# A change to a kernel

A Trainium2 kernel in raw Bass for eight cores. Each change is traced through the code before it is run; then its result is given, and at the end why.

## The inputs

From the reference program:

~~~python
kernel_name = 'mk_audio_tower_d1_tok_audfeat512_r4_d1e34b'
~~~

The reference program's inputs, by name, type and shape, before any split over the cores:

~~~text
x: float32 [32, 256, 23]
L0_tok_W: float32 [128, 115]
L0_tok_b: float32 [128]
L0_tok_gamma: float32 [128]
L0_tok_beta: float32 [128]
L0_attn_W_dq: float32 [128, 64]
L0_attn_W_uq: float32 [64, 128]
L0_attn_W_qr: float32 [64, 16]
L0_attn_W_dkv: float32 [128, 85]
L0_attn_W_ukv: float32 [85, 256]
L0_attn_W_kr: float32 [128, 16]
L0_attn_W_o: float32 [128, 128]
L0_attn_q_ln_g: float32 [64]
L0_attn_q_ln_b: float32 [64]
L0_attn_kv_ln_g: float32 [85]
L0_attn_kv_ln_b: float32 [85]
L0_ffn_gw1: float32 [128, 64]
L0_ffn_gb1: float32 [64]
L0_ffn_gw2: float32 [64, 8]
L0_ffn_gb2: float32 [8]
L0_ffn_we1: float32 [8, 128, 256]
L0_ffn_be1: float32 [8, 256]
L0_ffn_we2: float32 [8, 256, 128]
L0_ffn_be2: float32 [8, 128]
~~~

## The kernel

This version passes the check below. Parts that the changes do not touch are left out, as marked.

~~~python
from contextlib import ExitStack
import numpy as np
import concourse.bass as bass
from concourse import mybir
F32 = mybir.dt.float32
F32R = mybir.dt.float32r
BF16 = mybir.dt.bfloat16
ALU = mybir.AluOpType
ACT = mybir.ActivationFunctionType
AX = mybir.AxisListType
CORES = 8
B_ALL, T_IN, D_IN = 32, 256, 23
B = B_ALL // CORES
CTX = 5
T = T_IN - (CTX - 1)
TILE = T // 2
K_IN = CTX * D_IN
K_PAD = 120
D = 128
N_TOK = B * T
CH = 2 * T
N_CH = N_TOK // CH
CONV_CH = B_ALL * T // CH
CT = CH // TILE
HEADS, DH, R = 8, 16, 2
DQ = DH + R
Q_PROJ, KV_PROJ = D // 2, 2 * D // 3
ROT = HEADS * R
EXPERTS, HID = 8, 256
EPS = 1e-5
SCALE = float(1.0 / np.sqrt(np.float32(DQ)))
STACK = 3 * DQ
SLOT = 64
PROJ_W = 3 * D + 4 * ROT
STAT_W = D + Q_PROJ + KV_PROJ + 1
FRAME_PARTS = (1, 1, 2, 3, 3, 3, 3)
RING = 3
FOLD = 10
W_PIECES = 8
UNITS = N_CH * EXPERTS
ACTS = 8
WIDE = 256
GROUPS = ((0, 1), (1, B))
WARM = (8, 5, 8, 3, 8, 11, 6, 8, 8, 4)
PREPARED = 10
PACK = (("wdq", D, Q_PROJ), ("wdkv", D, KV_PROJ + 1), ("wkr", D, 2 * ROT), ("wo_t", D, D), ("eye", 128, 128),
        ("centre", D, D), ("wq_raw", Q_PROJ, D + 2 * ROT), ("wk_raw", KV_PROJ, 2 * D), ("q_gb", Q_PROJ, 2),
        ("kv_gb", KV_PROJ, 2))
FFN_PACK = (("be1", D, 2 * EXPERTS), ("be2", D, EXPERTS), ("gw1", D, 64), ("gb1", 64, 1), ("gw2", 65, EXPERTS))
TOKEN_PACK = (("trig", TILE, 2 * 4 * ROT), ("rank", TILE, EXPERTS))
R_EXP, R_DIFF, R_END = 2, 13, 24
def width(pack):
    return sum(cols for _, _, cols in pack)
def columns(tile, pack):
    views, at = {}, 0
    for name, rows, cols in pack:
        views[name] = tile[0:rows, at:at + cols]
        at += cols
    return views
def wait(eng, sem, value):
    if value > 0:
        eng.wait_ge(sem, value)
def build(nc, A, out):
    ctx = ExitStack()
    with ctx:
        def sb(name, shape, dt=F32, where=ctx):
            return where.enter_context(nc.sbuf_tensor(name, shape, dt))
        def sem(name):
            return ctx.enter_context(nc.semaphore(name))
# ... lines 70 to 90 left out
        warm = sb("warm", [TILE, 2])
        cell = sb("cell", [128, 2])
        held = sb("held", [1, 2])
        eye_r = sb("eye_r", [TILE, TILE], F32R)
# ... lines 95 to 103 left out
        sums = sb("sums", [TILE, 3, 2 * B])
# ... lines 105 to 137 left out
            def cb(name, shape, dt=F32):
                return sb(name, shape, dt, conv_mem)
# ... lines 140 to 143 left out
            squares = sb("squares", [TILE, 2 * B, STAT_W], where=square_mem)
# ... lines 145 to 154 left out
        W, F, K = columns(pack, PACK), columns(ffn_pack, FFN_PACK), columns(token_pack, TOKEN_PACK)
# ... lines 156 to 162 left out
        ps = ctx.enter_context(nc.psum_tensor("ps", [128, 8, 512], F32))
        def bank(k, rows, cols, at=0):
            return ps[0:rows, k, at:at + cols]
        def spread_bank(n):
            return BC + (n % 2 if n > EXPERTS else 0)
        TR = 0
        Y = (0, 4, 0, 0)
        S, P, M0, M1 = 2, 4, 6, 7
        G = (0, 1)
        BC, UP = 0, 2
        def score_bank(b, k):
            return TR if (b, k) == (B - 1, 1) else S
        def max_bank(b):
            return TR + 1 if b == B - 1 else S
        def score_t_bank(b, k):
            return S if (b, k) in ((B - 2, 2), (B - 1, 1)) else P
        DOWN = (6, 7)
        OUT = ((M0, 0), (M0, 0), (M1, 256), (M1, 256))
# ... lines 181 to 194 left out
        s_frames = [sem(f"s_frames{k}") for k in range(len(FRAME_PARTS))]
        s_m_dma, s_out = (s_m_dma0, s_m_dma1), (s_out0, s_out1)
        def relu_out(c):
            return relu_own[:, c * CH:c * CH + CH] if c < N_CH else relu_other[c % RING][:, :]
        def group_tiles(g):
            return slice(2 * GROUPS[g][0], 2 * GROUPS[g][1])
        def group(x, g):
            return x[:, GROUPS[g][0] * T:GROUPS[g][1] * T]
        def chunk(x, c):
            return x[:, c * CH:c * CH + CH]
        block = ctx.enter_context(nc.Block())
        @block.sync
        def _(sp):
# ... lines 208 to 234 left out
        def _(pool):
            pool.memset(held[:, :], 0.0)
            pool.memset(cell[:, 0:1], 0.0).then_inc(s_cell, 1)
            pool.memset(cell[:, 1:2], 1.0).then_inc(s_cell, 1)
            pool.memset(ones[:, :], 1.0).then_inc(s_pool_c, 1)
            pool.wait_ge(s_pool_c, 1)
# ... lines 241 to 254 left out
                def step(ins):
                    nonlocal done
                    done += 1
                    ins.then_inc(s_prepared, 1)
                    pool.wait_ge(s_prepared, done)
# ... lines 260 to 272 left out
            def split_weights(k):
                if k == 0:
                    pool.wait_ge(s_raw1, 16)
                n = EXPERTS * HID // W_PIECES
                cols = slice(k * n, k * n + n)
                pool.tensor_copy(w1_hi[:, cols], w1_raw[:, cols]).then_inc(s_wsplit, 1)
                pool.wait_ge(s_wsplit, 2 * k + 1)
                pool.tensor_tensor(w1_lo[:, cols], w1_raw[:, cols], w1_hi[:, cols].bitcast(F32), ALU.subtract)\
                    .then_inc(s_wsplit, 1)
            def rotate(b):
                q = b % 2
                pool.wait_ge(s_scaled, 2 * b + 2)
                ra = rope[q][:, :, :, :, :].rearrange("p t s a r -> p (t s a r)")
                pool.tensor_tensor(ra, ra, trig, ALU.mult).then_inc(s_pool, 1)
                pool.wait_ge(s_pool, b + 1)
                rr = rope[q][:, :, :, :, :].rearrange("p t s a (h r) -> p (t s) a h r", r=R)
                pool.tensor_tensor(x_tok[q][:, :, :, :, DH:].rearrange("p t s h r -> p (t s) h r"),
                                   rr[:, :, 0], rr[:, :, 1], ALU.add).then_inc(s_rope, 1)
            def causal(b, parts):
                p = b % 2
                for k in parts:
                    units, t = ((2, p1[p][:, :, :, :]), (4, p0[p][:, 0:2, :, 0:TILE]), (6, p0[p][:, 2:4, :, 0:TILE]))[k]
                    wait(pool, s_masked, 3 * b + k)
                    pool.wait_ge(s_exp, 6 * b + units)
                    pool.tensor_tensor(held[:, 0:1], held[:, 1:2], held[:, 1:2], ALU.mult)
                    v = t.rearrange("p a b q -> p (a b) q")
                    pool.affine_select(out=v, in_=v, compare_op=ALU.is_ge, fill=0.0, base=0,
                                       pattern=[[0, v.shape[1]], [1, TILE]], channel_multiplier=-1)\
                        .then_inc(s_masked, 1)
            def gate_power(c):
                pool.wait_ge(s_var2, c + 1)
                pool.tensor_tensor(st2[:, 1, :], st2[:, 3, :], half4[:, :], ALU.pow).then_inc(s_pow, 1)
# ... lines 305 to 340 left out
        def _(act):
# ... lines 342 to 358 left out
            act.wait_ge(s_fold, 2)
            act.activation(stat_hi[:, :], bank(4, D, STAT_W), ACT.Identity).then_inc(s_fold_hi, 1)
            act.wait_ge(s_fold, 3)
            act.activation(proj_hi[:, :], bank(5, D, PROJ_W), ACT.Identity).then_inc(s_fold_hi, 1)
            act.wait_ge(s_bn, CONV_CH + 1)
            act.activation(vecs[:, 10:11], vecs[:, 3:4], ACT.Sqrt).then_inc(s_root, 1)
            act.wait_ge(s_bn, CONV_CH + 2)
            for g in range(len(GROUPS)):
                act.activation(group(hs_hi, g), group(relu_own, g), ACT.Identity, scale=vecs[:, 8:9],
                               bias=vecs[:, 9:10]).then_inc(s_hs_hi, 1)
            def square(g):
                act.wait_ge(s_stat, g + 1)
                tiles = group_tiles(g)
                act.activation(squares[:, tiles, :], ps[0:TILE, tiles, 0:STAT_W], ACT.Square).then_inc(s_square, 1)
            def token_root(g):
                act.wait_ge(s_varis, g + 1)
                tiles = group_tiles(g)
                act.activation(sums[:, :, tiles], varis[:, :, tiles], ACT.Sqrt).then_inc(s_root, 1)
            def slots_high(b):
                x, sl = x_tok[b % 2], slots[b % 2]
                act.wait_ge(s_rope, b + 1)
                act.wait_ge(s_x, 4 * (b + 1))
                wait(act, s_tr, 4 * (b - 1))
                if b == 0:
                    act.wait_ge(s_pool_c, 3 + 4 + B)
                act.activation(sl[:, :, :, :, 0:DQ].rearrange("p t s h d -> p (t s h) d"),
                               x[:, :, :, :, :].rearrange("p t s h d -> p (t s h) d"), ACT.Identity)\
                    .then_inc(s_slot_hi, 1)
                for side in range(2):
                    at = DQ * (1 + side)
                    act.activation(sl[:, :, side, :, at:at + DQ], x[:, :, side, :, :], ACT.Identity)\
                        .then_inc(s_slot_hi, 1)
            def move_stack(b, k):
                act.wait_ge(s_tr, 4 * b + 2 * k + 1)
                wait(act, s_st, 6 * (b - 2))
                act.activation(stack[b % 3][:, 1 - k, :, 0:TILE],
                               bank(TR, 2 * SLOT, 4 * TILE).rearrange("p (a b) -> p a b", a=4), ACT.Identity)\
                    .then_inc(s_tr_act, 1)
            def max_out(b):
                act.wait_ge(s_mt, b + 1)
                wait(act, s_m_dma[b % 2], 32 * (b // 2))
                act.activation(neg_max_t[b % 2][:, :], bank(max_bank(b), HEADS, T), ACT.Identity).then_inc(s_mt_out, 1)
            def exp(b, u):
                half, k = u % 2, u // 2
                act.wait_ge(s_st, 6 * b + u + 1)
                if u == 0:
                    wait(act, s_pv, b - 1)
                dst = p1[b % 2][:, :, half, :] if k == 0 else p0[b % 2][:, 2 * k - 2:2 * k, half, :]
                src = bank(score_t_bank(b, k) + half, TILE, 4 * TILE if k == 0 else 2 * WIDE)\
                    .rearrange("p (a b) -> p a b", a=4 if k == 0 else 2)[:, :, 0:TILE if k == 0 else T]
                act.activation(dst, src, ACT.Exp, scale=SCALE).then_inc(s_exp, 1)
            def values_out(b):
                act.wait_ge(s_pv, b + 1)
                wait(act, s_ot, b)
                act.activation(o_sb[:, :, :], bank(M0, D, 2 * T).rearrange("p (a b) -> p a b", a=2), ACT.Identity)\
                    .then_inc(s_o_out, 1)
            def feat_out(b):
                act.wait_ge(s_nt, b + 1)
                wait(act, s_wo, b)
                act.activation(o_feat[:, :], bank(M1, D, T), ACT.Identity).then_inc(s_nt_out, 1)
            def gate_square(c):
                act.wait_ge(s_cen, c + 1)
                act.activation(sq2[:, :, :], bank(G[c], TILE, 4 * D).rearrange("p (a b) -> p a b", a=4), ACT.Square,
                               scale=float(D ** -0.5)).then_inc(s_sq2, 1)
            def gate_high(c):
                act.wait_ge(s_xt, c + 1)
                act.activation(chunk(xh, c), bank(G[c], D, CH), ACT.Identity).then_inc(s_xh, 1)
            def gate_relu(c):
                act.wait_ge(s_gate, c + 1)
                wait(act, s_logit, c)
                act.activation(gh[0:64, :], bank(G[c], 64, CH), ACT.Relu, bias=gb1).then_inc(s_gh, 1)
            def router_exp(c):
                act.wait_ge(s_router, R_END * c + R_EXP)
                act.activation(rt[0][:, :, :], rt[1][:, :, :], ACT.Exp).then_inc(s_rexp, 1)
            def router_tanh(c):
                act.wait_ge(s_router, R_END * c + R_DIFF)
                act.activation(rs[:, 4, :], rs[:, 3, :], ACT.Tanh, scale=0.5).then_inc(s_rexp, 1)
            def combine_out(c):
                act.wait_ge(s_ct, c + 1)
                act.activation(comb_t[c][:, :], bank(G[c], D, CH), ACT.Identity).then_inc(s_ct_out, 1)
            square(0)
            token_root(0)
            slots_high(0)
            square(1)
            move_stack(0, 0)
            move_stack(0, 1)
            token_root(1)
            act.activation(warm[:, 1:2], cell[0:TILE, 0:1], ACT.Exp)
            act.wait_ge(s_pick, 16)
            act.wait_ge(s_blank, 1)
            for i in range(B - 1):
                slots_high(i + 1)
                if i >= 2:
                    values_out(i - 2)
                if i == 0:
                    act.activation(pick[0:2 * EXPERTS, :, :], pick_raw[:, :, :], ACT.Identity).then_inc(s_picked, 1)
                if i >= 1:
                    exp(i - 1, 0)
                    exp(i - 1, 1)
                move_stack(i + 1, 0)
                if i >= 1:
                    exp(i - 1, 2)
                    exp(i - 1, 3)
                move_stack(i + 1, 1)
                max_out(i)
                if i >= 2:
                    feat_out(i - 2)
                if i >= 1:
                    exp(i - 1, 4)
                    exp(i - 1, 5)
            z = B - 1
            values_out(z - 2)
# ... lines 471 to 491 left out
            def gelu(n):
                e, p = n % EXPERTS, n % ACTS
                wait(act, s_down, n - ACTS + 1)
                for half in range(2):
                    act.wait_ge(s_up, 2 * n + half + 1)
                    act.activation(act_f[p][:, half, :], bank(UP + 2 * (n % 2) + half, D, CH), ACT.Gelu,
                                   bias=be1[:, 2 * e + half:2 * e + half + 1]).then_inc(s_gelu, 1)
# ... lines 499 to 521 left out
        def _(dve):
            V = nc.vector
            count = {}
            def link(ins, s=s_prep):
                count[s] = count.get(s, 0) + 1
                ins.then_inc(s, 1)
                dve.wait_ge(s, count[s])
            def newton(v, r, w, s):
                link(V.tensor_tensor(w, r, r, ALU.mult), s)
                link(V.scalar_tensor_tensor(w, w, -0.5, v, op0=ALU.mult, op1=ALU.mult), s)
                link(V.scalar_tensor_tensor(r, w, 1.5, r, op0=ALU.add, op1=ALU.mult), s)
# ... lines 533 to 539 left out
            for x in stack_mem:
                V.tensor_copy(x[:, 8 * T:], cell[:, 0:1].to_broadcast([128, WIDE - T])).then_inc(s_blank, 1)
            dve.wait_ge(s_pack, 16)
            V.tensor_reduce(vecs[:, 11:12], wdq, AX.X, ALU.add).then_inc(s_rowsum, 1)
            V.tensor_reduce(vecs[:, 13:14], wdkv[:, 0:KV_PROJ], AX.X, ALU.add).then_inc(s_rowsum, 1)
            for c in range(CONV_CH):
                dve.wait_ge(s_relu, c + 1)
                V.bn_stats(bn[:, c, :], relu_out(c)).then_inc(s_bn, 1)
                if c == FOLD + 1:
                    dve.wait_ge(s_fold, 1)
                    V.tensor_copy(yq_t[:, :], bank(6, Q_PROJ, D)).then_inc(s_fold_lo, 1)
                    V.tensor_copy(yk_t[:, :], bank(6, KV_PROJ, D, D)).then_inc(s_fold_lo, 1)
                if c == FOLD + 2:
                    V.tensor_copy(eye_r[:, :], eye[0:TILE, 0:TILE]).then_inc(s_fold_lo, 1)
            dve.wait_ge(s_bn, CONV_CH)
            link(V.bn_aggr(bn_mv[:, :], bn[:, :, :].rearrange("p a b -> p (a b)")))
# ... lines 556 to 568 left out
            link(V.scalar_tensor_tensor(w, w, -0.5, v, op0=ALU.mult, op1=ALU.mult))
            link(V.scalar_tensor_tensor(vecs[:, 8:9], w, 1.5, gr, op0=ALU.add, op1=ALU.mult))
            V.scalar_tensor_tensor(vecs[:, 9:10], vecs[:, 8:9], neg, beta, op0=ALU.mult, op1=ALU.add).then_inc(s_bn, 1)
            dve.wait_ge(s_bn, CONV_CH + 2)
            def token_sums(g):
                dve.wait_ge(s_square, g + 1)
                tiles = group_tiles(g)
                for k, (at, n) in enumerate(((0, D), (D, Q_PROJ), (D + Q_PROJ, KV_PROJ))):
                    V.tensor_reduce(sums[:, k, tiles], squares[:, tiles, at:at + n], AX.X, ALU.add).then_inc(s_prep, 1)
                count[s_prep] += 3
            def token_var(g):
                dve.wait_ge(s_prep, count[s_prep])
                tiles = group_tiles(g)
                v, w, x = varis[:, :, tiles], rwork[:, :, tiles], sums[:, :, tiles]
                link(V.tensor_scalar(v[:, 0, :], x[:, 0, :], 1.0 / D, EPS, ALU.mult, ALU.add))
                link(V.tensor_scalar(w[:, 0, :], v[:, 0, :], EPS, None, ALU.mult))
                link(V.scalar_tensor_tensor(v[:, 1, :], x[:, 1, :], 1.0 / Q_PROJ, w[:, 0, :],
                                            op0=ALU.mult, op1=ALU.add))
                V.scalar_tensor_tensor(v[:, 2, :], x[:, 2, :], 1.0 / KV_PROJ, w[:, 0, :],
                                       op0=ALU.mult, op1=ALU.add).then_inc(s_varis, 1)
            def token_rstd(g):
                dve.wait_ge(s_varis, g + 1)
                dve.wait_ge(s_root, g + 2)
                tiles = group_tiles(g)
                link(V.reciprocal(rstd[:, :, tiles], sums[:, :, tiles]))
                newton(varis[:, :, tiles], rstd[:, :, tiles], rwork[:, :, tiles], s_prep)
            def scale(b):
                q, t0 = b % 2, 2 * b
                dve.wait_ge(s_proj, b + 1)
                if b >= 2:
                    dve.wait_ge(s_slot_hi, 3 * (b - 1))
                    dve.wait_ge(s_slot_lo, 2 * (b - 1))
                y = ps[0:TILE, Y[b]:Y[b] + 2, :]
                def per_token(k, shape):
                    return rstd[:, k, t0:t0 + 2].rearrange("p (t a) -> p t a", a=1).to_broadcast(shape)
                V.tensor_tensor(rope[q][:, :, 1, :, :].rearrange("p t a r -> p t (a r)"),
                                y[:, :, 3 * D + 2 * ROT:PROJ_W], per_token(0, [TILE, 2, 2 * ROT]), ALU.mult)
                for t in range(2):
                    r_q = rstd[:, 1, t0 + t:t0 + t + 1]
                    V.scalar_tensor_tensor(rope[q][:, t, 0, :, :].rearrange("p a r -> p (a r)"),
                                           y[:, t, 3 * D:3 * D + 2 * ROT], r_q, bias_row[:, 2 * D:],
                                           op0=ALU.mult, op1=ALU.add).then_inc(s_scaled, 1)
                for t in range(2):
                    for side in range(2):
                        V.scalar_tensor_tensor(x_tok[q][:, t, side, :, 0:DH],
                                               y[:, t, side * D:side * D + D].rearrange("p (h d) -> p h d", d=DH),
                                               rstd[:, 1 + side, t0 + t:t0 + t + 1],
                                               bias_row[:, side * D:side * D + D].rearrange("p (h d) -> p h d", d=DH),
                                               op0=ALU.mult, op1=ALU.add).then_inc(s_x, 1)
                V.tensor_tensor(v_ones[b][:, :, :, 0:DH],
                                y[:, :, 2 * D:3 * D].rearrange("p t (h d) -> p t h d", d=DH),
                                rstd[:, 2, t0:t0 + 2].rearrange("p (t a b) -> p t a b", a=1, b=1)
                                .to_broadcast([TILE, 2, HEADS, DH]), ALU.mult).then_inc(s_v, 1)
            def slots_low(b):
                dve.wait_ge(s_slot_hi, 3 * b + 1)
                for side in range(2):
                    at = DQ * (2 - side)
                    V.tensor_tensor(slots[b % 2][:, :, side, :, at:at + DQ], x_tok[b % 2][:, :, side, :, :],
                                    slots[b % 2][:, :, side, :, 0:DQ].bitcast(F32), ALU.subtract).then_inc(s_slot_lo, 1)
            def move_stack(b, k):
                dve.wait_ge(s_tr, 4 * b + 2 * k + 2)
                wait(dve, s_st, 6 * (b - 2))
                V.tensor_copy(stack[b % 3][:, 1 - k, :, TILE:],
                              bank(TR + 1, 2 * SLOT, 4 * TILE).rearrange("p (a b) -> p a b", a=4)).then_inc(s_tr_dve, 1)
            def neg_maximum(b, u):
                half, k = u % 2, u // 2
                dve.wait_ge(s_score, 6 * b + u + 1)
                if u == 0:
                    wait(dve, s_mt, b - 1)
                dst = neg_max[b % 2][:, 0, half, :] if k == 0 else neg_max[b % 2][:, 1, half, 2 * k - 2:2 * k]
                src = bank(score_bank(b, k) + half, TILE, 4 * TILE if k == 0 else 2 * WIDE)\
                    .rearrange("p (a b) -> p a b", a=4 if k == 0 else 2)[:, :, 0:TILE if k == 0 else T]
                V.tensor_reduce(dst, src, AX.X, ALU.max, negate=True).then_inc(s_max, 1)
            def normalise(b):
                dve.wait_ge(s_ot, b + 1)
                wait(dve, s_nt, b)
                o = bank(M1, TILE, 512).rearrange("p (a c) -> p a c", c=32)
                V.reciprocal(o_rec[:, :, :], o[:, :, DH:DH + 1]).then_inc(s_rec, 1)
                dve.wait_ge(s_rec, b + 1)
                V.tensor_tensor(o_tok[:, :, :].rearrange("p t (a d) -> p (t a) d", d=DH), o[:, :, 0:DH],
                                o_rec[:, :, :].to_broadcast([TILE, 16, DH]), ALU.mult).then_inc(s_o_norm, 1)
            def residual(b):
                dve.wait_ge(s_wo, b + 1)
                hb = h[:, b * T:(b + 1) * T]
                V.scalar_tensor_tensor(hb, bank(OUT[b][0], D, T, OUT[b][1]), o_bias[:, :], hb, op0=ALU.add, op1=ALU.add)\
                    .then_inc(s_resid, 1)
            def gate_var(c):
                dve.wait_ge(s_sq2, c + 1)
                V.tensor_reduce(st2[:, 0, :], sq2[:, :, :], AX.X, ALU.add).then_inc(s_chain2, 1)
                dve.wait_ge(s_chain2, 4 * c + 1)
                V.tensor_scalar(st2[:, 3, :], st2[:, 0, :], EPS, None, ALU.add).then_inc(s_var2, 1)
            def gate_rstd(c):
                r, w, v = (st2[:, k, :] for k in (1, 2, 3))
                dve.wait_ge(s_pow, c + 1)
                V.tensor_tensor(w, r, r, ALU.mult).then_inc(s_chain2, 1)
                dve.wait_ge(s_chain2, 4 * c + 2)
                V.scalar_tensor_tensor(w, w, -0.5, v, op0=ALU.mult, op1=ALU.mult).then_inc(s_chain2, 1)
                dve.wait_ge(s_chain2, 4 * c + 3)
                V.scalar_tensor_tensor(r, w, 1.5, r, op0=ALU.add, op1=ALU.mult).then_inc(s_chain2, 1)
            def gate_norm(c):
                dve.wait_ge(s_chain2, 4 * c + 4)
                wait(dve, s_xt, c)
                V.tensor_tensor(xn[:, :, :], bank(G[c], TILE, 4 * D).rearrange("p (a b) -> p a b", a=4),
                                st2[:, 1, :].rearrange("p (a b) -> p a b", b=1).to_broadcast([TILE, CT, D]),
                                ALU.mult).then_inc(s_xn, 1)
            def gate_low(c):
                dve.wait_ge(s_xh, c + 1)
                V.tensor_tensor(chunk(xl, c), bank(G[c], D, CH), chunk(xh, c).bitcast(F32), ALU.subtract)\
                    .then_inc(s_xl, 1)
            def router(c, ops):
# ... lines 679 to 683 left out
                def over(v):
                    return v.rearrange("p (t a) -> p t a", a=1).to_broadcast(shape)
                def first_largest(k, v, top, sel, tmp):
                    if k == 1:
                        return V.tensor_tensor(sel, v, over(top), ALU.is_equal)
                    if k == 2:
                        return V.tensor_tensor(sel, sel, ranks, ALU.mult)
                    if k == 3:
                        return V.tensor_reduce(tmp, sel, AX.X, ALU.max)
                    return V.tensor_tensor(sel, sel, over(tmp), ALU.is_equal)
                for k in ops:
# ... lines 695 to 731 left out
                    elif k == 22:
                        wait(dve, s_ct, c)
                        op = V.tensor_copy(cat[:, :, 0:EXPERTS], t[2])
                    elif k == 23:
# ... lines 736 to 741 left out
            V.tensor_tensor(group(hs_lo, 0), group(h, 0), group(hs_hi, 0).bitcast(F32), ALU.subtract)\
                .then_inc(s_hs_lo, 1)
            dve.wait_ge(s_fold_hi, 2)
            dve.wait_ge(s_fold, 4)
            V.tensor_tensor(proj_lo[:, :], bank(5, D, PROJ_W), proj_hi[:, :].bitcast(F32), ALU.subtract)\
                .then_inc(s_fold_lo, 1)
            V.tensor_copy(bias_row[:, :], bank(7, TILE, 2 * D + 2 * ROT)).then_inc(s_fold_lo, 1)
            V.tensor_copy(v_bias[:, :], bank(7, D, 1, 300)).then_inc(s_fold_lo, 1)
            token_sums(0)
            token_var(0)
            token_rstd(0)
            scale(0)
            slots_low(0)
            token_sums(1)
            move_stack(0, 0)
            token_var(1)
            move_stack(0, 1)
            token_rstd(1)
            for i in range(B - 1):
                scale(i + 1)
                neg_maximum(i, 0)
                neg_maximum(i, 1)
                slots_low(i + 1)
                neg_maximum(i, 2)
                neg_maximum(i, 3)
                if i == 1:
                    dve.wait_ge(s_fold, 5)
                    V.tensor_copy(be2_hi[:, :], bank(M0, D, D, 304)).then_inc(s_be2, 1)
                    dve.wait_ge(s_be2, 2)
                    V.tensor_tensor(be2_lo[:, :], bank(M0, D, D, 304), be2_hi[:, :].bitcast(F32), ALU.subtract)\
                        .then_inc(s_be2, 1)
                    V.tensor_copy(o_bias[:, :], bank(M0, D, 1, 300)).then_inc(s_fold_lo, 1)
                    dve.wait_ge(s_fold_lo, 8)
                move_stack(i + 1, 0)
                neg_maximum(i, 4)
                neg_maximum(i, 5)
                if i >= 2:
                    normalise(i - 2)
                move_stack(i + 1, 1)
                if i >= 2:
                    residual(i - 2)
            z = B - 1
            neg_maximum(z, 0)
            neg_maximum(z, 1)
            neg_maximum(z, 2)
            normalise(z - 2)
# ... lines 788 to 797 left out
            def weigh(n):
                p = n % ACTS
                dve.wait_ge(s_gelu, 2 * n + 2)
                dve.wait_ge(s_bc, n + 1)
                share = bank(spread_bank(n), D, CH).rearrange("p (a b) -> p a b", a=1).to_broadcast([D, 2, CH])
                V.tensor_tensor(act_f[p][:, :, :], act_f[p][:, :, :], share, ALU.mult).then_inc(s_weighed, 1)
            def finish(c):
                halves = 1 + c // (N_CH - 1)
                dve.wait_ge(s_resid, B)
                dve.wait_ge(s_down, EXPERTS * (c + 1))
                for k in range(halves):
                    cols = slice(k * CH // halves, (k + 1) * CH // halves)
                    V.tensor_tensor(total[c][:, cols], bank(DOWN[c], D, CH)[:, cols], chunk(h, c)[:, cols], ALU.add)\
                        .then_inc(s_total, 1)
# ... lines 812 to 833 left out
        def _(pe):
            mm = nc.tensor.matmul
            def three(dst, w_hi, w_lo, x_hi, x_lo, first=True, last=True):
                mm(dst, w_hi, x_hi, start=first, stop=False)
                mm(dst, w_hi, x_lo, start=False, stop=False)
                return mm(dst, w_lo, x_hi, start=False, stop=last)
            def fold():
                mm(bank(4, D, D), centre, eye, start=True, stop=True)
                mm(bank(4, D, Q_PROJ, D), centre, wdq, start=True, stop=True)
                mm(bank(4, D, KV_PROJ + 1, D + Q_PROJ), centre, wdkv, start=True, stop=True)\
                    .then_inc(s_fold, 1)
                pe.wait_ge(s_fold_lo, 2)
                mm(bank(5, D, D), yq_t[:, :], wq_g[:, 0:D], start=True, stop=True)
                mm(bank(5, D, 2 * D, D), yk_t[:, :], wk_g[:, :], start=True, stop=True)
                mm(bank(5, D, 2 * ROT, 3 * D), yq_t[:, :], wq_g[:, D:], start=True, stop=True)
                mm(bank(5, D, 2 * ROT, 3 * D + 2 * ROT), centre, wkr, start=True, stop=True)\
                    .then_inc(s_fold, 1)
                pe.wait_ge(s_wide, 2)
                mm(bank(7, TILE, D), bq_wide[:, :], wq_raw[:, 0:D], start=True, stop=True)
                mm(bank(7, TILE, D, D), bkv_wide[:, :], wk_raw[:, 0:D], start=True, stop=True)
                mm(bank(7, TILE, 2 * ROT, 2 * D), bq_wide[:, :], wq_raw[:, D:], start=True, stop=True)
                mm(bank(7, D, 1, 300), wk_raw[:, D:], kv_gb[:, 1:2], start=True, stop=True).then_inc(s_fold, 1)
            def keep_warm(n, k):
                for _ in range(n):
                    mm(bank(k, 128, 512), idle[:, 0:128], idle[:, :], start=True, stop=True)
# ... lines 859 to 862 left out
            for c in range(CONV_CH):
                if c in first_of:
                    pe.wait_ge(first_of[c], 16)
                wait(pe, s_relu, c - 3)
                mm(bank(c % 4, D, CH), conv_w, chunk(frames, c), start=True, stop=True).then_inc(s_conv, 1)
                if c == FOLD:
                    pe.wait_ge(s_prepared, PREPARED)
                    mm(bank(6, Q_PROJ, D), wdq, centre, start=True, stop=True)
                    mm(bank(6, KV_PROJ, D, D), wdkv[:, 0:KV_PROJ], centre, start=True, stop=True).then_inc(s_fold, 1)
            fold()
            keep_warm(WARM[5], M0)
            def stat(g):
                pe.wait_ge((s_hs_lo, s_hs_lo1)[g], 1)
                pe.wait_ge(s_fold_lo, 4 if g == 0 else 7)
                tiles = group_tiles(g)
                for j in range(tiles.start, tiles.stop):
                    t = slice(j * TILE, (j + 1) * TILE)
                    last = three(bank(j, TILE, STAT_W), hs_hi[:, t], hs_lo[:, t], stat_hi[:, :], stat_lo[:, :])
                last.then_inc(s_stat, 1)
            def project(b):
                if b < 2:
                    pe.wait_ge(s_square, 1 + b)
                    pe.wait_ge(s_fold_lo, 7)
                else:
                    pe.wait_ge(s_tr_act, 2 * b)
                    pe.wait_ge(s_tr_dve, 2 * b)
                for t in range(2):
                    tt = slice(b * T + t * TILE, b * T + (t + 1) * TILE)
                    last = three(bank(Y[b] + t, TILE, PROJ_W), hs_hi[:, tt], hs_lo[:, tt], proj_hi[:, :], proj_lo[:, :])
                last.then_inc(s_proj, 1)
            def to_stack(b, k):
                if b >= 1:
                    pe.wait_ge(s_tr_act, 2 * b + k)
                pe.wait_ge(s_slot_hi, 3 * b + 3)
                pe.wait_ge(s_slot_lo, 2 * b + 2)
                pe.wait_ge(s_v, b + 1)
                for t in range(2):
                    wait(pe, (s_tr_act, s_tr_dve)[t], 2 * b + k)
                    for j in range(4):
                        src = slots[b % 2][:, t, 1 - k, 2 * j:2 * j + 2, :].rearrange("p h d -> p (h d)")
                        last = mm(bank(TR + t, D, TILE, j * TILE), src, eye_r[:, :], start=True, stop=True)
                    last.then_inc(s_tr, 1)
            def wide(b, half, side, m):
                at = (4 * side + m) * T
                return stack_mem[b % 3][SLOT * half:SLOT * half + SLOT, at:at + WIDE]
            def score(b, k):
                st, at = stack[b % 3], score_bank(b, k)
                if k == 0:
                    wait(pe, s_mt_out, b)
                    if b == 0:
                        pe.wait_ge(s_blank, 5)
                    pe.wait_ge(s_tr_act, 2 * b + 2)
                    pe.wait_ge(s_tr_dve, 2 * b + 2)
                if at == S:
                    wait(pe, s_max, 6 * b + (2 if b == B - 1 and k else 2 * k))
                if k == 0:
                    dst = [bank(at + half, TILE, 4 * TILE).rearrange("p (a b) -> p a b", a=4) for half in range(2)]
                    for j in range(4):
                        for half in range(2):
                            rows = slice(SLOT * half, SLOT * half + SLOT)
                            mm(dst[half][:, j], st[rows, 0, j, 0:TILE], st[rows, 1, j, 0:TILE],
                               start=j == 0, stop=False, skip_group_check=True)
                    for half in range(2):
                        mm(dst[half], eye_bf, mask, start=False, stop=True, skip_group_check=True).then_inc(s_score, 1)
                else:
                    dst = [bank(at + half, TILE, 2 * WIDE).rearrange("p (a b) -> p a b", a=2) for half in range(2)]
                    for j in range(2):
                        m = 2 * k - 2 + j
                        for half in range(2):
                            mm(dst[half][:, j], st[SLOT * half:SLOT * half + SLOT, 0, m, TILE:], wide(b, half, 1, m),
                               start=j == 0, stop=False, skip_group_check=True)
                    for half in range(2):
                        mm(dst[half][:, :, TILE:T], eye_bf, mask[:, 0:2, :], start=False, stop=True,
                           skip_group_check=True).then_inc(s_score, 1)
            def score_t(b, k, warm_up=0):
                st, at = stack[b % 3], score_t_bank(b, k)
                if k == 0:
                    pe.wait_ge(s_v, 2)
                if (b, k) == (B - 2, 2):
                    pe.wait_ge(s_max, 6 * B)
                else:
                    wait(pe, s_exp, {(B - 1, 0): 6 * b - 2, (B - 1, 1): 6 * b, (B - 1, 2): 6 * b + 2}
                         .get((b, k), 6 * b + 2 * k))
                keep_warm(warm_up, at)
                if k == 0:
                    pe.wait_ge(s_m_dma[b % 2], 32 * (b // 2 + 1))
                for j in range(4 if k == 0 else 2):
                    m = j if k == 0 else 2 * k - 2 + j
                    for half in range(2):
                        rows = slice(SLOT * half, SLOT * half + SLOT)
                        if k == 0:
                            last = mm(bank(at + half, TILE, TILE, j * TILE), st[rows, 1, j, TILE:], st[rows, 0, j, TILE:],
                                      start=True, stop=True)
                        else:
                            last = mm(bank(at + half, TILE, WIDE, j * WIDE), st[rows, 1, m, 0:TILE], wide(b, half, 0, m),
                                      start=True, stop=True)
                        if j == (3 if k == 0 else 1):
                            last.then_inc(s_st, 1)
            def max_t(b):
                pe.wait_ge(s_max, 6 * b + 6)
                for t in range(2):
                    last = nc.tensor.transpose(bank(max_bank(b), HEADS, TILE, t * TILE),
                                               neg_max[b % 2][:, t, :, :].rearrange("p a b -> p (a b)"),
                                               eye[0:TILE, 0:TILE])
                last.then_inc(s_mt, 1)
            def values(b):
                q = b % 2
                wait(pe, s_o_out if b and OUT[b - 1][0] == M1 else s_resid, b)
                if b == 0:
                    pe.wait_ge(s_fold_lo, 8)
                pe.wait_ge(s_masked, 3 * b + 3)
                pe.wait_ge(s_v, b + 1)
                o = bank(M0, D, 2 * T).rearrange("p (g t) -> p g t", g=2)
                for g in range(2):
                    for j in range(4):
                        mm(o[32 * j:32 * j + 32, g], v_ones[b][:, 0, 4 * g + j, :], p0[q][:, j, g, :],
                           start=g == 0, stop=False, skip_group_check=True)
                    for j in range(4):
                        last = mm(o[32 * j:32 * j + 32, g, TILE:], v_ones[b][:, 1, 4 * g + j, :],
                                  p1[q][:, j, g, :], start=False, stop=True, skip_group_check=True)
                last.then_inc(s_pv, 1)
            def values_t(b):
                wait(pe, s_resid if b and OUT[b - 1][0] == M1 else s_nt_out, b)
                pe.wait_ge(s_o_out, b + 1)
                for t in range(2):
                    for g in range(2):
                        last = nc.tensor.transpose(bank(M1, TILE, D, (2 * t + g) * D),
                                                   o_sb[:, g, t * TILE:t * TILE + TILE], eye)
                last.then_inc(s_ot, 1)
            def normed_t(b):
                pe.wait_ge(s_o_norm, b + 1)
                for t in range(2):
                    last = nc.tensor.transpose(bank(M1, D, TILE, t * TILE), o_tok[:, t, :], eye[0:TILE, 0:TILE])
                last.then_inc(s_nt, 1)
            def output(b):
                pe.wait_ge(s_nt_out, b + 1)
                mm(bank(OUT[b][0], D, T, OUT[b][1]), wo_t, o_feat[:, :], start=True, stop=True).then_inc(s_wo, 1)
            def gate_centre(c):
                pe.wait_ge(s_resid, 2 * c + 2)
                if c == 0:
                    pe.wait_ge(s_max, 6 * B - 2)
                for j in range(CT):
                    t = slice(c * CH + j * TILE, c * CH + (j + 1) * TILE)
                    last = mm(bank(G[c], TILE, D, j * D), h[:, t], centre, start=True, stop=True)
                last.then_inc(s_cen, 1)
            def gate_t(c):
                pe.wait_ge(s_xn, c + 1)
                for j in range(CT):
                    last = nc.tensor.transpose(bank(G[c], D, TILE, j * TILE), xn[:, j, :], eye[0:TILE, 0:TILE])
                last.then_inc(s_xt, 1)
            def gate(c):
                pe.wait_ge(s_xl, c + 1)
                if c == 0:
                    pe.wait_ge(s_gsplit, 2)
                three(bank(G[c], 64, CH), gw1_hi[:, :], gw1_lo[:, :], chunk(xh, c), chunk(xl, c)).then_inc(s_gate, 1)
            def logits(c):
                pe.wait_ge(s_gh, c + 1)
                for j in range(CT):
                    last = mm(bank(G[c], TILE, EXPERTS, EXPERTS * j), gh[:, j * TILE:j * TILE + TILE], gw2,
                              start=True, stop=True)
                last.then_inc(s_logit, 1)
            def combine_t(c):
                pe.wait_ge(s_router, R_END * (c + 1))
                for j in range(CT):
                    last = mm(bank(G[c], D, TILE, j * TILE), cat[:, j, :], eye_r[:, :], start=True, stop=True)
                last.then_inc(s_ct, 1)
            def up(n):
                c, e = divmod(n, EXPERTS)
                if n < 2:
                    pe.wait_ge(s_exp, 6 * B - 2 + 2 * n)
                    pe.wait_ge(s_wsplit, 2 * W_PIECES)
                for half in range(2):
                    wait(pe, s_gelu, 2 * (n - 2) + half + 1)
                    cols = slice(e * HID + half * D, e * HID + half * D + D)
                    three(bank(UP + 2 * (n % 2) + half, D, CH), w1_hi[:, cols], w1_lo[:, cols],
                          chunk(xh, c), chunk(xl, c)).then_inc(s_up, 1)
            def spread(n):
                c, e = divmod(n, EXPERTS)
                pe.wait_ge(s_ct_out, c + 1)
                if n == 0:
                    pe.wait_ge(s_picked, 1)
                wait(pe, s_weighed, n - 1 if n > EXPERTS else n)
                mm(bank(spread_bank(n), D, CH), pick[:, e, :], comb_t[c][:, :], start=True, stop=True).then_inc(s_bc, 1)
            def bias(c):
                pe.wait_ge(s_be2, 3)
                pe.wait_ge(s_ct_out, c + 1)
                pe.wait_ge(*((s_o_out, B), (s_resid, B))[c])
                mm(bank(DOWN[c], D, CH), be2_hi[:, :], comb_t[c][:, :], start=True, stop=False)
                mm(bank(DOWN[c], D, CH), be2_lo[:, :], comb_t[c][:, :], start=False, stop=False)
            def down(n):
                c, e = divmod(n, EXPERTS)
                pe.wait_ge(s_raw2, 16)
                pe.wait_ge(s_weighed, n + 1)
                for half in range(2):
                    cols = slice(e * HID + half * D, e * HID + half * D + D)
                    last = mm(bank(DOWN[c], D, CH), w2[:, cols], act_f[n % ACTS][:, half, :], start=False,
                              stop=e == EXPERTS - 1 and half == 1)
                last.then_inc(s_down, 1)
            pe.wait_ge(s_relu, CONV_CH)
            stat(0)
            project(0)
            keep_warm(WARM[0], M1)
            stat(1)
            pe.wait_ge(s_v, 1)
            keep_warm(WARM[7], TR)
            to_stack(0, 0)
            project(1)
            keep_warm(WARM[1], M1)
            to_stack(0, 1)
            pe.wait_ge(s_masks, 16)
            keep_warm(WARM[2], M1)
            for i in range(B - 1):
                score(i, 0)
                if i >= 2:
                    values(i - 2)
                else:
                    keep_warm(WARM[3 + 5 * i], M1)
                if i >= 1:
                    score_t(i - 1, 0)
                score(i, 1)
                to_stack(i + 1, 0)
                if i >= 1:
                    score_t(i - 1, 1)
                else:
                    keep_warm(WARM[3], M1)
                score(i, 2)
                if i >= 2:
                    values_t(i - 2)
                to_stack(i + 1, 1)
                if i >= 1:
                    score_t(i - 1, 2)
                max_t(i)
                if i >= 2:
                    normed_t(i - 2)
                if i + 2 < B:
                    project(i + 2)
                if i >= 2:
                    output(i - 2)
                if i == 0:
                    pe.wait_ge(s_fold_lo, 7)
                    mm(bank(M0, D, 1, 300), wo_t, v_bias[:, :], start=True, stop=True)
                    pe.wait_ge(s_be2, 1)
                    mm(bank(M0, D, D, 304), be2_two[:, :], eye,
                       start=True, stop=True).then_inc(s_fold, 1)
            z = B - 1
            score(z, 0)
            values(z - 2)
            score(z, 1)
            values_t(z - 2)
            score_t(z - 1, 0)
            score(z, 2)
# ... lines 1114 to 1165 left out
def packed(pack, arrays):
    rows = max(r for _, r, _ in pack)
    rows = 128 if rows > TILE else rows
    return np.concatenate([np.pad(arrays[n], ((0, rows - arrays[n].shape[0]), (0, cols - arrays[n].shape[1])))
                           for n, _, cols in pack], 1)
def kernel(**inputs):
# ... lines 1172 to 1207 left out
    for core in range(CORES):
# ... lines 1209 to 1211 left out
    aps = {n[3:-5]: nc.dram_tensor(n, v.shape, mybir.dt.from_np(v.dtype), kind="ExternalInput").ap()
           for n, v in per_core[0].items()}
    out = nc.dram_tensor("out_dram", (D, N_TOK), F32, kind="ExternalOutput").ap()
# ... lines 1215 to 1218 left out
~~~

## The check

Each version is built for the chip and then run in the instruction-level simulator with its race detector on. The run must end, and the outputs must be finite and agree with the reference within bounds. A version can fail by a data race, a semaphore race, a deadlock, NaN or inf, wrong values, a read of memory that it has not written, or a refusal by the build. The simulator fills memory that was never written with NaN and refuses most reads of bytes that still belong to an earlier tile.

## Change 1, to the kernel above

~~~diff
--- before.py
+++ after.py
@@ -41,6 +41,7 @@
 ACTS = 8
 WIDE = 256
 GROUPS = ((0, 1), (1, B))
+STATS = ((0, 1), (1, 2), (2, B))
 WARM = (8, 5, 8, 3, 8, 11, 6, 8, 8, 4)
 PREPARED = 10
 PACK = (("wdq", D, Q_PROJ), ("wdkv", D, KV_PROJ + 1), ("wkr", D, 2 * ROT), ("wo_t", D, D), ("eye", 128, 128),
@@ -170,6 +171,8 @@
         S, P, M0, M1 = 2, 4, 6, 7
         G = (0, 1)
         BC, UP = 0, 2
+        def stack_bank(b, k):
+            return S if (b, k) == (0, 1) else TR
         def score_bank(b, k):
             return TR if (b, k) == (B - 1, 1) else S
         def max_bank(b):
@@ -198,6 +201,8 @@
             return relu_own[:, c * CH:c * CH + CH] if c < N_CH else relu_other[c % RING][:, :]
         def group_tiles(g):
             return slice(2 * GROUPS[g][0], 2 * GROUPS[g][1])
+        def stat_tiles(g):
+            return slice(2 * STATS[g][0], 2 * STATS[g][1])
         def group(x, g):
             return x[:, GROUPS[g][0] * T:GROUPS[g][1] * T]
         def chunk(x, c):
@@ -368,11 +373,17 @@
                                bias=vecs[:, 9:10]).then_inc(s_hs_hi, 1)
             def square(g):
                 act.wait_ge(s_stat, g + 1)
-                tiles = group_tiles(g)
+                tiles = stat_tiles(g)
                 act.activation(squares[:, tiles, :], ps[0:TILE, tiles, 0:STAT_W], ACT.Square).then_inc(s_square, 1)
+            def square_sums(b):
+                act.wait_ge(s_stat, b + 1 if b < 2 else 3)
+                for j in (2 * b, 2 * b + 1):
+                    for k, (at, n) in enumerate(((0, D), (D, Q_PROJ), (D + Q_PROJ, KV_PROJ))):
+                        act.activation(squares[:, j, at:at + n], ps[0:TILE, j, at:at + n], ACT.Square,
+                                       accum_out=sums[:, k, j:j + 1]).then_inc(s_square, 1)
             def token_root(g):
                 act.wait_ge(s_varis, g + 1)
-                tiles = group_tiles(g)
+                tiles = stat_tiles(g)
                 act.activation(sums[:, :, tiles], varis[:, :, tiles], ACT.Sqrt).then_inc(s_root, 1)
             def slots_high(b):
                 x, sl = x_tok[b % 2], slots[b % 2]
@@ -392,7 +403,7 @@
                 act.wait_ge(s_tr, 4 * b + 2 * k + 1)
                 wait(act, s_st, 6 * (b - 2))
                 act.activation(stack[b % 3][:, 1 - k, :, 0:TILE],
-                               bank(TR, 2 * SLOT, 4 * TILE).rearrange("p (a b) -> p a b", a=4), ACT.Identity)\
+                               bank(stack_bank(b, k), 2 * SLOT, 4 * TILE).rearrange("p (a b) -> p a b", a=4), ACT.Identity)\
                     .then_inc(s_tr_act, 1)
             def max_out(b):
                 act.wait_ge(s_mt, b + 1)
@@ -438,12 +449,13 @@
                 act.activation(comb_t[c][:, :], bank(G[c], D, CH), ACT.Identity).then_inc(s_ct_out, 1)
             square(0)
             token_root(0)
+            square_sums(1)
             slots_high(0)
-            square(1)
+            square_sums(2)
             move_stack(0, 0)
+            token_root(1)
             move_stack(0, 1)
-            token_root(1)
-            act.activation(warm[:, 1:2], cell[0:TILE, 0:1], ACT.Exp)
+            square_sums(3)
             act.wait_ge(s_pick, 16)
             act.wait_ge(s_blank, 1)
             for i in range(B - 1):
@@ -461,6 +473,9 @@
                     exp(i - 1, 3)
                 move_stack(i + 1, 1)
                 max_out(i)
+                if i == 0:
+                    token_root(2)
+                    act.activation(warm[:, 1:2], cell[0:TILE, 0:1], ACT.Exp)
                 if i >= 2:
                     feat_out(i - 2)
                 if i >= 1:
@@ -572,13 +587,14 @@
             dve.wait_ge(s_bn, CONV_CH + 2)
             def token_sums(g):
                 dve.wait_ge(s_square, g + 1)
-                tiles = group_tiles(g)
+                tiles = stat_tiles(g)
                 for k, (at, n) in enumerate(((0, D), (D, Q_PROJ), (D + Q_PROJ, KV_PROJ))):
                     V.tensor_reduce(sums[:, k, tiles], squares[:, tiles, at:at + n], AX.X, ALU.add).then_inc(s_prep, 1)
                 count[s_prep] += 3
             def token_var(g):
                 dve.wait_ge(s_prep, count[s_prep])
-                tiles = group_tiles(g)
+                dve.wait_ge(s_square, (1, 7, 19)[g])
+                tiles = stat_tiles(g)
                 v, w, x = varis[:, :, tiles], rwork[:, :, tiles], sums[:, :, tiles]
                 link(V.tensor_scalar(v[:, 0, :], x[:, 0, :], 1.0 / D, EPS, ALU.mult, ALU.add))
                 link(V.tensor_scalar(w[:, 0, :], v[:, 0, :], EPS, None, ALU.mult))
@@ -589,7 +605,7 @@
             def token_rstd(g):
                 dve.wait_ge(s_varis, g + 1)
                 dve.wait_ge(s_root, g + 2)
-                tiles = group_tiles(g)
+                tiles = stat_tiles(g)
                 link(V.reciprocal(rstd[:, :, tiles], sums[:, :, tiles]))
                 newton(varis[:, :, tiles], rstd[:, :, tiles], rwork[:, :, tiles], s_prep)
             def scale(b):
@@ -629,7 +645,7 @@
                 dve.wait_ge(s_tr, 4 * b + 2 * k + 2)
                 wait(dve, s_st, 6 * (b - 2))
                 V.tensor_copy(stack[b % 3][:, 1 - k, :, TILE:],
-                              bank(TR + 1, 2 * SLOT, 4 * TILE).rearrange("p (a b) -> p a b", a=4)).then_inc(s_tr_dve, 1)
+                              bank(stack_bank(b, k) + 1, 2 * SLOT, 4 * TILE).rearrange("p (a b) -> p a b", a=4)).then_inc(s_tr_dve, 1)
             def neg_maximum(b, u):
                 half, k = u % 2, u // 2
                 dve.wait_ge(s_score, 6 * b + u + 1)
@@ -751,12 +767,11 @@
             token_var(0)
             token_rstd(0)
             scale(0)
+            token_var(1)
             slots_low(0)
-            token_sums(1)
             move_stack(0, 0)
-            token_var(1)
+            token_rstd(1)
             move_stack(0, 1)
-            token_rstd(1)
             for i in range(B - 1):
                 scale(i + 1)
                 neg_maximum(i, 0)
@@ -775,9 +790,13 @@
                 move_stack(i + 1, 0)
                 neg_maximum(i, 4)
                 neg_maximum(i, 5)
+                if i == 0:
+                    token_var(2)
                 if i >= 2:
                     normalise(i - 2)
                 move_stack(i + 1, 1)
+                if i == 0:
+                    token_rstd(2)
                 if i >= 2:
                     residual(i - 2)
             z = B - 1
@@ -872,16 +891,16 @@
             fold()
             keep_warm(WARM[5], M0)
             def stat(g):
-                pe.wait_ge((s_hs_lo, s_hs_lo1)[g], 1)
+                pe.wait_ge((s_hs_lo, s_hs_lo1, s_hs_lo1)[g], 1)
                 pe.wait_ge(s_fold_lo, 4 if g == 0 else 7)
-                tiles = group_tiles(g)
+                tiles = stat_tiles(g)
                 for j in range(tiles.start, tiles.stop):
                     t = slice(j * TILE, (j + 1) * TILE)
                     last = three(bank(j, TILE, STAT_W), hs_hi[:, t], hs_lo[:, t], stat_hi[:, :], stat_lo[:, :])
                 last.then_inc(s_stat, 1)
             def project(b):
                 if b < 2:
-                    pe.wait_ge(s_square, 1 + b)
+                    pe.wait_ge(s_square, (1, 13)[b])
                     pe.wait_ge(s_fold_lo, 7)
                 else:
                     pe.wait_ge(s_tr_act, 2 * b)
@@ -893,14 +912,17 @@
             def to_stack(b, k):
                 if b >= 1:
                     pe.wait_ge(s_tr_act, 2 * b + k)
+                elif k == 1:
+                    pe.wait_ge(s_square, 7)
                 pe.wait_ge(s_slot_hi, 3 * b + 3)
                 pe.wait_ge(s_slot_lo, 2 * b + 2)
                 pe.wait_ge(s_v, b + 1)
                 for t in range(2):
-                    wait(pe, (s_tr_act, s_tr_dve)[t], 2 * b + k)
+                    if b >= 1:
+                        pe.wait_ge((s_tr_act, s_tr_dve)[t], 2 * b + k)
                     for j in range(4):
                         src = slots[b % 2][:, t, 1 - k, 2 * j:2 * j + 2, :].rearrange("p h d -> p (h d)")
-                        last = mm(bank(TR + t, D, TILE, j * TILE), src, eye_r[:, :], start=True, stop=True)
+                        last = mm(bank(stack_bank(b, k) + t, D, TILE, j * TILE), src, eye_r[:, :], start=True, stop=True)
                     last.then_inc(s_tr, 1)
             def wide(b, half, side, m):
                 at = (4 * side + m) * T
@@ -1060,31 +1082,29 @@
                 last.then_inc(s_down, 1)
             pe.wait_ge(s_relu, CONV_CH)
             stat(0)
+            keep_warm(3, M0)
             project(0)
-            keep_warm(WARM[0], M1)
             stat(1)
+            stat(2)
             pe.wait_ge(s_v, 1)
-            keep_warm(WARM[7], TR)
+            keep_warm(8, TR)
             to_stack(0, 0)
+            to_stack(0, 1)
             project(1)
-            keep_warm(WARM[1], M1)
-            to_stack(0, 1)
             pe.wait_ge(s_masks, 16)
-            keep_warm(WARM[2], M1)
             for i in range(B - 1):
                 score(i, 0)
                 if i >= 2:
                     values(i - 2)
-                else:
-                    keep_warm(WARM[3 + 5 * i], M1)
                 if i >= 1:
                     score_t(i - 1, 0)
+                else:
+                    pe.wait_ge(s_square, 19)
+                    keep_warm(12, M1)
                 score(i, 1)
                 to_stack(i + 1, 0)
                 if i >= 1:
                     score_t(i - 1, 1)
-                else:
-                    keep_warm(WARM[3], M1)
                 score(i, 2)
                 if i >= 2:
                     values_t(i - 2)
@@ -1094,16 +1114,16 @@
                 max_t(i)
                 if i >= 2:
                     normed_t(i - 2)
-                if i + 2 < B:
-                    project(i + 2)
-                if i >= 2:
-                    output(i - 2)
                 if i == 0:
                     pe.wait_ge(s_fold_lo, 7)
                     mm(bank(M0, D, 1, 300), wo_t, v_bias[:, :], start=True, stop=True)
                     pe.wait_ge(s_be2, 1)
                     mm(bank(M0, D, D, 304), be2_two[:, :], eye,
                        start=True, stop=True).then_inc(s_fold, 1)
+                if i + 2 < B:
+                    project(i + 2)
+                if i >= 2:
+                    output(i - 2)
             z = B - 1
             score(z, 0)
             values(z - 2)
~~~

### Trace

1. Hunks in order.
 - `STATS` splits the statistics into three groups; `stack_bank(b, k)` gives banks 2,3 for (0,1) and 0,1 otherwise; `stat_tiles` is new.
 - ACT: `square` uses `stat_tiles`; `square_sums(b)` is new, with `accum_out=sums[:, k, j:j+1]` and six `s_square` increments; `token_root` uses the new tiles; `move_stack` reads `stack_bank`. The calls are reordered, and `token_root(2)` and the Exp warm-up sit after `max_out(0)`.
 - DVE: `token_var` waits `s_square` for (1, 7, 19); `token_sums(1)` is gone; `move_stack` reads `stack_bank + 1`; `token_var(2)` and `token_rstd(2)` are added at i = 0.
 - PE: three `stat` calls; `project(1)` waits for 13; `to_stack` has new waits and banks; the warm-ups change; the `wo_t`/`be2_two` products go ahead of `project(i + 2)`.

2. Counts. `square(0)` gives 1, `square_sums(1)` adds 2*3 for 7, `square_sums(2)` gives 13, and `square_sums(3)` gives 19. All come from ACT in queue order, so each threshold names one exact prefix. `s_stat` reaches 3, and the waits are 1, 2, 3, 3. `s_root` starts at 1 from `vecs`, then 2, 3, 4, matching `g + 2`. `s_varis` reaches 3. `count[s_prep]` is dynamic, so dropping `token_sums(1)` removes its three increments from both sides.

3. Statistics banks. `stat(0)` writes 0,1; `stat(1)` writes 2,3; `stat(2)` writes 4..7. Are old readers of 4..7 finished? `stat_lo`, `proj_lo`, `bias_row` and `v_bias` are covered by `pe.wait_ge(s_fold_lo, 4 if g == 0 else 7)`, and `proj_hi` by DVE's `s_fold_hi` wait before `proj_lo`. `keep_warm(3, M0)` writes bank 6 with only 4 reached, but bank 6 was last read by the `yq_t` and `yk_t` copies, and `fold()` waits for `s_fold_lo` 2. The three matmuls there touch nothing live.

4. Does `sums` hold ready values? For j = 2, `accum_out=sums[:, 0, 2:3]` is [TILE, 1], from a [TILE, 128] input in bank 2. ScalarE may read PSUM and has an accumulator output. `token_var(1)` waits for 7 before reading tiles 2,3; `token_var(2)` waits for 19 before tiles 4..7. `token_root(1)` overwrites `sums` 2,3 only after `s_varis` 2, whose DVE instruction follows the linked reads of `x[:, 0]` and `x[:, 1]` and itself reads `x[:, 2]`. The squares of tiles 2..7 have no printed reader left, while `token_sums(0)` reads tiles 0,1, which no new ACT write names.

5. First stack, banks 0,1. `pe.wait_ge(s_v, 1)` orders the warm-up in bank 0 and `to_stack(0, 0)` after `scale(0)` has read 0,1. Second stack, banks 2,3: could `square_sums(1)` still be reading them? The `elif k == 1: pe.wait_ge(s_square, 7)` orders that. No other reader of 2,3 exists yet. ACT waits `s_tr` 3 and reads bank 2; DVE waits 4 and reads bank 3.

6. `score(0, 0)` overwrites 2,3. Its own waits include `s_tr_act` 2 and `s_tr_dve` 2, and the second increments are exactly `move_stack(0, 1)` on the two engines. That closes the bank and the completeness of the stack. `to_stack(1, 0)` returns to 0,1: `s_tr_act` 2 and `s_tr_dve` 2 cover `move_stack(0, 0)`. `to_stack(1, 1)` needs 3 and 3, `project(2)` needs 4 and 4. The conversion of `wait(...)` to `if b >= 1` drops, for b = 0 and k = 1, a wait of 1 that protected banks 0,1, which that trip no longer writes.

7. `project(1)` writes 4,5 after 13, so tiles 4,5 have been squared. Bank 6 and bank 7: `pe.wait_ge(s_square, 19)` precedes `keep_warm(12, M1)`, and the later products in M0 are behind it on PE. While `project(1)` and `score(0, 0)` run, ACT may read 6,7: different banks. `score_t(0, 0)` writes 4,5 after `s_v` 2, so `scale(1)` is done.

8. Does the new order close a cycle at the start? ACT `square_sums(1)` needs `stat(1)`, issued before PE's `s_v` wait. `token_var(1)` on DVE needs 7, which ACT reaches before `slots_high(0)`. `slots_high(0)` needs `s_x` 4 from `scale(0)`, ahead of `token_var(1)`. DVE `token_rstd(1)` needs `s_root` 3; ACT issues it after `move_stack(0, 0)`, which needs `s_tr` 1, which needs `slots_low(0)`, already earlier on DVE. `to_stack(0, 1)` needs 7 only. All advance.

9. At i = 0, DVE does `neg_maximum(0, 5)`, `token_var(2)`, `move_stack(1, 1)`, `token_rstd(2)`. The last needs `s_root` 4, behind ACT's `max_out(0)`, which needs `max_t(0)`, which needs `s_max` 6 and `to_stack(1, 1)`. `to_stack(1, 1)` needs `s_tr_act` 3, `s_tr_dve` 3 and slots of batch 1, all earlier. `token_var(2)` needs 19, reached by ACT before its loop, with `stat(2)` long issued. `scale(2)` comes after the linked newton of group 2, and `scale(1)` after that of group 1.

10. The moved product block waits `s_fold_lo` 7 (already met) and `s_be2` 1 before `project(2)`. Could the producer of `s_be2` 1 stand behind `rotate(2)`, which needs `s_scaled` 6 and hence `project(2)`? That first producer is in the lines left out; no printed line places it there. DVE's own `s_be2` increments come after the `s_fold` 5 wait at i = 1, so they are not the first. No cycle shows in print.

11. `squares` lives in `square_mem`, and what later takes those bytes is left out, as is any SP or Pool wait on `s_square`. The printed uses bear on it partly: `exp(0, ..)` follows `square_sums(3)` on ACT and behind `s_st`, after PE's wait for 19. `scale(0)` and `slots_high(0)` outputs were already live with `squares` before. This stays open but no failure is visible.

12. Removed warm-ups carried no waits and wrote bank 7 or 0 without readers. The Exp warm-up writes only `warm`; its move affects table loads alone.

13. Weighing: no printed access lacks an order and no printed wait lacks its increment. The riskiest new access is the second stack in banks 2,3, closed by `pe.wait_ge(s_square, 7)` before it and by `pe.wait_ge(s_tr_dve, 2 * b + 2)` with its ACT twin before the scores. The remaining doubt is the unseen `s_be2` producer and the reuse of `squares`. The forecast is a pass.

Verdict before the run: it passes the check (chance of passing: 76 in 100).

### Result

The version passed the check.

## Why change 1 passed

A near version failed with a data race:

~~~text
PsumBankConflict: PSUM bank conflict (core 0): PE WRITE(ps) and the earlier DVE READ(ps) both use PSUM bank 7, partitions 0-31, and nothing orders them: the earlier instruction is DVE instruction #42 and engine PE is only synchronized with DVE instructions through #39.
Prior Instruction I-624 : DVE TensorCopy out=[dt.float32@v_bias_set:[[1, 128], [1, 1]]] in=[dt.float32@ps_set+3884:[[4096, 128], [1, 1]]]  update:S[s_fold_lo]++1
[cut]
~~~

From that version to this one:

~~~diff
--- before.py
+++ after.py
@@ -1083,5 +1083,5 @@
             pe.wait_ge(s_relu, CONV_CH)
             stat(0)
-            keep_warm(3, M1)
+            keep_warm(3, M0)
             project(0)
             stat(1)
~~~

The easiest place to break is the PE warm-up issued right after `stat(0)`. Its bank must have no pending reader. At that point the latest waits of PE on DVE are those of `stat(0)`: `s_hs_lo` 1 and `pe.wait_ge(s_fold_lo, 4 if g == 0 else 7)` with g = 0, that is 4. Neither reaches the copies of bank 7.

DVE issues the copies of bank 7, `bias_row` and `v_bias`, after the `proj_lo` subtraction. The `v_bias` copy is the increment that brings `s_fold_lo` to 7, and PE waits for 7 only inside `project(0)`, after the warm-up.

The near version wrote M1, bank 7, there. Its message names that pair: the PE write against the DVE TensorCopy of `v_bias`, instruction #42, with PE synchronized only through #39.

This version has `keep_warm(3, M0)`, bank 6. The last printed DVE reads of bank 6 before it are the `yq_t` and `yk_t` copies, and `fold()` holds PE with `pe.wait_ge(s_fold_lo, 2)` first. In the kernel before the change the bank 7 warm-up, `keep_warm(WARM[0], M1)`, stood after `project(0)`, behind its wait for 7.

The second stack in banks 2 and 3 is ordered by `pe.wait_ge(s_square, 7)` against ACT's squares, and by the `s_tr_act` and `s_tr_dve` waits of 2 before `score(0, 0)`.

The trace in hindsight. The forecast was right. Step 3 decided it: it places the new warm-up on bank 6 with only 4 reached on `s_fold_lo`, and closes it by the wait for 2 in `fold()`. Step 13 ranks the second stack as riskiest, while the near version failed at the warm-up, which step 3 had closed. Step 4 is false where it says "The squares of tiles 2..7 have no printed reader left" only if another reader exists, and none is printed, so it stands. Step 8 is too short where it says that `to_stack(0, 1)` needs 7 only: it also waits `s_slot_hi` 3, `s_slot_lo` 2 and `s_v` 1, but `to_stack(0, 0)` has already waited for the same counts, so its conclusion holds. Steps 10 and 11 rested on left-out lines: the first `s_be2` producer and the reuse of the `squares` bytes. The pass settles both for the simulator; the chip is not run.

To carry over. When a warm-up matmul is moved ahead of another PE step, check that the waits PE has already passed cover the last read of the PSUM bank it writes, not the waits of the step that now follows it.
